# A change to a kernel

A Trainium2 kernel in raw Bass for eight cores. Each change is traced through the code before it is run; then its result is given, and at the end why.

## The inputs

From the reference program:

~~~python
kernel_name = 'mk_macaron_d1_jaxref_1024_54a90f'
def setup_inputs(seed: int = 0):
    np.random.seed(seed)
    _w = jnp.asarray
    def _L0_attn_setup():
        import jax, jax.numpy as jnp
        import numpy as np
        D_IN = 1024
        D_ATT = 1024
        D_OUT = 1024
        N, S = (8, 4096)
        key = jax.random.key(seed)
        ks = jax.random.split(key, 5)
        sc_in = 1.0 / np.sqrt(D_IN)
        sc_att = 1.0 / np.sqrt(D_ATT)
        return {'x': jax.random.normal(ks[0], (N, S, D_IN), dtype=jnp.float32), 'Wq': jax.random.normal(ks[1], (D_IN, D_ATT), dtype=jnp.float32) * sc_in, 'bq': jnp.zeros((D_ATT,), dtype=jnp.float32), 'Wk': jax.random.normal(ks[2], (D_IN, D_ATT), dtype=jnp.float32) * sc_in, 'bk': jnp.zeros((D_ATT,), dtype=jnp.float32), 'Wv': jax.random.normal(ks[3], (D_IN, D_ATT), dtype=jnp.float32) * sc_in, 'bv': jnp.zeros((D_ATT,), dtype=jnp.float32), 'Wo': jax.random.normal(ks[4], (D_ATT, D_OUT), dtype=jnp.float32) * sc_att, 'bo': jnp.zeros((D_OUT,), dtype=jnp.float32)}
    _L0_attn_in = _L0_attn_setup()
    def _L0_ffn_setup():
        import jax, jax.numpy as jnp
        import numpy as np
        D_MODEL = 1024
        key = jax.random.key(seed)
        k_x, k_w, k_a1, k_a2 = jax.random.split(key, 4)
        x = jax.random.normal(k_x, (4, 2048, D_MODEL), dtype=jnp.float32)
        weight = jax.random.normal(k_w, (D_MODEL, D_MODEL), dtype=jnp.float32) * 0.02
        aux_weight1 = jax.random.normal(k_a1, (D_MODEL, D_MODEL), dtype=jnp.float32) * 0.02
        aux_weight2 = jax.random.normal(k_a2, (D_MODEL, D_MODEL), dtype=jnp.float32) * 0.02
        bias = jnp.zeros((D_MODEL,), dtype=jnp.float32)
        return {'x': x, 'weight': weight, 'aux_weight1': aux_weight1, 'aux_weight2': aux_weight2, 'bias': bias}
    _L0_ffn_in = _L0_ffn_setup()
    _d = {
        "L0_attn_x": _L0_attn_in["x"],
        "L0_attn_Wq": _L0_attn_in["Wq"],
        "L0_attn_bq": _L0_attn_in["bq"],
        "L0_attn_Wk": _L0_attn_in["Wk"],
        "L0_attn_bk": _L0_attn_in["bk"],
        "L0_attn_Wv": _L0_attn_in["Wv"],
        "L0_attn_bv": _L0_attn_in["bv"],
        "L0_attn_Wo": _L0_attn_in["Wo"],
        "L0_attn_bo": _L0_attn_in["bo"],
        "L0_ffn_weight": _L0_ffn_in["weight"],
        "L0_ffn_aux_weight1": _L0_ffn_in["aux_weight1"],
        "L0_ffn_aux_weight2": _L0_ffn_in["aux_weight2"],
        "L0_ffn_bias": _L0_ffn_in["bias"],
    }
    _x0 = _d["L0_attn_x"]
    _d["L0_attn_x"] = jax.random.normal(jax.random.fold_in(jax.random.key(seed), 1), (32, 2048, 1024), dtype=_x0.dtype)
    del _x0
    return _d
~~~

## The kernel

This version passes the check below. Parts that the changes do not touch are left out, as marked.

~~~python
import numpy as np
import concourse.bass as bass
import concourse.mybir as mybir
from concourse.bass_utils import run_bass_kernel_spmd
F32 = mybir.dt.float32
BF16 = mybir.dt.bfloat16
AF = mybir.ActivationFunctionType
ALU = mybir.AluOpType
AX = mybir.AxisListType
NCORES = 8
SEQ_PER_CORE = 4
S_LEN = 2048
D = 1024
TILE = 512
NT = SEQ_PER_CORE * S_LEN // TILE
NB = 4 * NT
TPS = S_LEN // TILE
NCH = D // 128
NPE = 6
KLATE = 8 * NT - 8
def build_program():
    nc = bass.Bass("TRN2", target_bir_lowering=False)
    x_d = nc.dram_tensor("x", [SEQ_PER_CORE * S_LEN, D], F32, kind="ExternalInput").ap()
    wt_d = nc.dram_tensor("Wt", [D, D], F32, kind="ExternalInput").ap()
    a1_d = nc.dram_tensor("A1", [D, D], F32, kind="ExternalInput").ap()
    a2_d = nc.dram_tensor("A2", [D, D], F32, kind="ExternalInput").ap()
    wq_d = nc.dram_tensor("Wq", [D, D], F32, kind="ExternalInput").ap()
    wk_d = nc.dram_tensor("Wk", [D, D], F32, kind="ExternalInput").ap()
    wv_d = nc.dram_tensor("Wv", [D, D], F32, kind="ExternalInput").ap()
    wo_d = nc.dram_tensor("Wo", [D, D], F32, kind="ExternalInput").ap()
    bcol_d = {n: nc.dram_tensor(n, [128, NCH], F32, kind="ExternalInput").ap() for n in ("bq", "bk", "bv")}
    brow_d = {n: nc.dram_tensor(n, [D], F32, kind="ExternalInput").ap() for n in ("bo", "bfn")}
    ibf_d = nc.dram_tensor("Ibf", [128, 128], BF16, kind="ExternalInput").ap()
    out_d = nc.dram_tensor("out", [SEQ_PER_CORE * S_LEN, D], F32, kind="ExternalOutput").ap()
    y1sp = nc.dram_tensor("y1sp", [NT, 128, 4 * D], F32, kind="Internal").ap()
    u2sp = nc.dram_tensor("u2sp", [NT, 128, 4 * D], BF16, kind="Internal").ap()
    def sb(name, cols, dt=F32):
        return nc.alloc_sbuf_tensor(name, [128, cols], dt).ap()
    Mb = sb("Mb", NCH * D, BF16)
    W1 = sb("W1", NCH * D, BF16)
    W2 = sb("W2", NCH * D, BF16)
    W3 = sb("W3", NCH * D, BF16)
    XR = [sb(f"xr{i}", 4 * D) for i in range(3)]
    BF, BO = sb("BF", D), sb("BO", D)
    Tr = [sb(f"tr{i}", D) for i in range(4)]
    U = [sb(f"u{i}", D, BF16) for i in range(4)]
    UF = [sb(f"uf{i}", D, BF16) for i in range(4)]
    U2F = [sb(f"u2f{i}", 4 * D, BF16) for i in range(2)]
    ER = [sb(f"er{i}", TILE) for i in range(4)]
    RR = [sb(f"rr{i}", TILE) for i in range(4)]
    W4 = sb("W4", NCH * D, BF16)
    ibf = sb("ibf", 128, BF16)
    bcol = {n: sb(n + "_s", NCH) for n in ("bq", "bk", "bv")}
# ... lines 54 to 58 left out
    rs = {n: [sb(f"rs{n}_{i}", 3) for i in range(4)] for n in (1, 2)}
# ... lines 60 to 64 left out
    PP = [nc.alloc_psum_tensor(f"pp{i}", [128, D], F32).ap() for i in range(4)]
    HB = [PP[i // 2][:, 512 * (i % 2): 512 * (i % 2) + 512] for i in range(8)]
    psT = [HB[6 + i].bitcast(BF16) for i in range(2)]
    sem = nc.alloc_semaphore
    s_ibf, s_bcol, s_bf, s_bo = sem("s_ibf"), sem("s_bcol"), sem("s_bf"), sem("s_bo")
    s_w1 = [[sem(f"s_w1_{h}_{c}") for c in range(NCH)] for h in range(3)]
    s_a2 = [sem(f"s_a2_{c}") for c in range(NCH)]
    s_wk, s_wv, s_wq, s_wo = sem("s_wk"), sem("s_wv"), sem("s_wq"), sem("s_wo")
    s_x = [sem(f"s_x{i}") for i in range(3)]
# ... lines 74 to 80 left out
    s_u2t = [sem(f"s_u2t{i}") for i in range(4)]
    s_u3t = [sem(f"s_u3t{i}") for i in range(4)]
    p_pt, p_m, p_t1, p_f1, p_k, p_v = (sem(n) for n in ("p_pt", "p_m", "p_t1", "p_f1", "p_k", "p_v"))
    p_q, p_o, p_f2, p_last = (sem(n) for n in ("p_q", "p_o", "p_f2", "p_last"))
    a_nb = sem("a_nb")
    a_pt, a_m, a_t1, a_th1, a_n2, a_kr = (sem(n) for n in ("a_pt", "a_m", "a_t1", "a_th1", "a_n2", "a_kr"))
    a_q, a_ln, a_w, a_g, a_th2 = (sem(n) for n in ("a_q", "a_ln", "a_w", "a_g", "a_th2"))
    v_pt, v_m = sem("v_pt"), sem("v_m")
    v_const, v_s1, v_n1, v_b1, v_y1, v_s2, v_kv, v_sum = (
        sem(n) for n in ("v_const", "v_s1", "v_n1", "v_b1", "v_y1", "v_s2", "v_kv", "v_sum"))
    v_qf, v_V, v_bo, v_y2, v_s3, v_bf, v_out, v_last = (
        sem(n) for n in ("v_qf", "v_V", "v_bo", "v_y2", "v_s3", "v_bf", "v_out", "v_last"))
    g_r1, g_r2, g_n3 = sem("g_r1"), sem("g_r2"), sem("g_n3")
    def yslot(k):
        return (k + 1) % 3
    OPAIR = [PP[3], PP[2], PP[1], PP[3]]
    def qbank(k, c):
        return HB[(0, 1, 6, 7)[c % 4] if k == 0 else (1, 4, 6, 2, 4, 7, 1, 6)[c]]
# ... lines 99 to 106 left out
    def U1BUF(b):
        return U[b] if b < 4 else U[b % 2]
    def F1PAIR(b):
        return PP[(1, 2, 0)[b % 3]] if b < NPE else PP[3 - 3 * (b % 2)]
    def turned1(b):
        return 16 * ((b - NPE) // 4 + 1)
    def kbank(c):
        return PP[1 + c % 2][:, 0:512]
    def vbank(c):
        return PP[1 + c % 2][:, 512:1024]
    def sync_program(s):
        s.dma_start(out=ibf, in_=ibf_d).then_inc(s_ibf, 16)
        for n in ("bq", "bk", "bv"):
            s.dma_start(out=bcol[n], in_=bcol_d[n]).then_inc(s_bcol, 16)
        def load_x(k):
            s.dma_start(out=XR[k % 3].rearrange("p (sb d) -> p sb d", d=D),
                        in_=x_d[k * TILE:(k + 1) * TILE, :].rearrange("(sb p) d -> p sb d", p=128),
                        ).then_inc(s_x[k % 3], 16)
        for c in range(NCH):
            s.wait_ge(s_w1[2][c], 16)
        load_x(0)
        s.dma_start(out=BF, in_=brow_d["bfn"].partition_broadcast(128)).then_inc(s_bf, 16)
        for c in range(NCH):
            s.wait_ge(s_a2[c], 16)
        load_x(1)
        s.wait_ge(s_wv, 16)
        load_x(2)
        s.dma_start(out=BO, in_=brow_d["bo"].partition_broadcast(128)).then_inc(s_bo, 16)
        for k in range(NT):
            s.wait_ge(v_y1, 4 * (k + 1))
            s.dma_start(out=y1sp[k], in_=XR[k % 3]).then_inc(s_y1st[k % 3], 16)
            if k == NT - 1:
                s.wait_ge(s_u2st[0], 16)
                for i in range(2):
                    s.dma_start(out=Q0F[i], in_=u2sp[0][:, 2 * D * i: 2 * D * i + 2 * D]).then_inc(s_q0f, 16)
            for q in range(4):
                s.wait_ge(s_u2t[q], 16 * (k + 1))
            s.dma_start(out=u2sp[k], in_=U2F[k % 2]).then_inc(s_u2st[k % 2], 16)
            if k + 3 < NT:
                s.wait_ge(s_y1st[k % 3], 16 * (k // 3 + 1))
                s.wait_ge(a_n2, 4 * (k + 1))
                load_x(k + 3)
        def load_y1(k):
            s.dma_start(out=XR[yslot(k)], in_=y1sp[k]).then_inc(s_y1ld[yslot(k)], 16)
        def load_u2(k):
            s.dma_start(out=U2F[k % 2], in_=u2sp[k]).then_inc(s_u2ld[k % 2], 16)
        for i in range(3):
            s.wait_ge(s_y1st[i], 16 * ((NT + 2 - i) // 3))
        for i in range(2):
            s.wait_ge(s_u2st[i], 16 * (NT // 2))
        s.wait_ge(a_n2, NB)
        load_y1(0)
        load_y1(1)
        s.wait_ge(p_v, 8 * NT)
# ... lines 161 to 187 left out
    def gpsimd_program(g):
        def load_chunk(dst, src, c, done, lo=0, hi=D):
            g.dma_start(out=dst[:, D * c + lo: D * c + hi], in_=src[128 * c: 128 * c + 128, lo:hi]).then_inc(done, 16)
        def load(dst, src, done):
            g.dma_start(out=dst.rearrange("p (c d) -> p c d", d=D),
                        in_=src.rearrange("(c p) d -> p c d", p=128)).then_inc(done, 16)
        for c in range(NCH):
            load_chunk(W2, a1_d, c, s_w1[0][c], 0, 512)
            load_chunk(W1, wt_d, c, s_w1[0][c], 0, 512)
        for c in range(NCH):
            load_chunk(W2, a1_d, c, s_w1[1][c], 512, D)
        for c in range(NCH):
            load_chunk(W1, wt_d, c, s_w1[2][c], 512, D)
        for c in range(NCH):
            load_chunk(W3, a2_d, c, s_a2[c])
        g.wait_ge(v_const, 1)
        def rstd_ln1(b):
            r = rs[1][b % 4]
            g.wait_ge(v_s1, b + 1)
            if b >= 4:
                g.wait_ge(v_n1, b - 3)
            g.tensor_tensor(out=r[:, 1:2], in0=r[:, 0:1], in1=c_mhalf, op=ALU.pow).then_inc(g_r1, 1)
        def rstd_ln2(b):
            r = rs[2][b % 4]
            g.wait_ge(v_s2, b + 1)
            if b >= 4:
                g.wait_ge(a_n2, b - 3)
            g.tensor_tensor(out=r[:, 1:2], in0=r[:, 0:1], in1=c_mhalf, op=ALU.pow).then_inc(g_r2, 1)
        for b in range(4):
            rstd_ln1(b)
        g.wait_ge(p_pt, 16)
        g.wait_ge(s_x[1], 16)
        load(W1, wk_d, s_wk)
        load(W2, wv_d, s_wv)
        rstd_ln1(4)
        rstd_ln1(5)
        for b in range(4):
            rstd_ln2(b)
        rstd_ln1(6)
        rstd_ln2(4)
        rstd_ln1(7)
        rstd_ln2(5)
        rstd_ln1(8)
        g.wait_ge(p_m, 8)
        for j in range(NB):
            if j + 9 < NB:
                rstd_ln1(j + 9)
            if j + 6 < NB:
                rstd_ln2(j + 6)
            if 8 <= j < 8 + NCH:
                load_chunk(W3, wq_d, j - 8, s_wq)
            elif 8 + NCH <= j < 8 + 2 * NCH:
                load_chunk(W4, wo_d, j - 8 - NCH, s_wo)
        def norm3(b):
            m, r = mv[2][b % 4], rs[2][b % 4]
            g.wait_ge(v_s3, b + 1)
            g.tensor_scalar(out=r[:, 0:1], in0=m[:, 1:2], scalar1=1e-5, scalar2=None, op0=ALU.add)
            g.tensor_scalar(out=r[:, 2:3], in0=m[:, 0:1], scalar1=-1.0, scalar2=None, op0=ALU.mult)
            g.drain()
            g.tensor_tensor(out=r[:, 1:2], in0=r[:, 0:1], in1=c_mhalf, op=ALU.pow)
            g.drain()
            if b >= 4:
                g.wait_ge(s_u3t[b % 4], 16 * (b // 4))
            g.tensor_scalar(out=U[b % 4], in0=XR[yslot(b // 4)][:, D * (b % 4): D * (b % 4) + D], scalar1=r[:, 2:3],
                            scalar2=r[:, 1:2], op0=ALU.add, op1=ALU.mult).then_inc(g_n3, 1)
        g.wait_ge(a_n2, NB)
        for q in range(4):
            g.wait_ge(s_u1t[q], turned1(NB - 4 + q))
            g.wait_ge(s_u2t[q], 16 * (NB // 4))
        for b in range(NB):
            norm3(b)
    def tensor_program(t):
        def p_matmuls(mlo, h, loaded, count):
            for c in range(NCH):
                if loaded is not None:
                    t.wait_ge(loaded[c], count)
                for m in range(mlo, mlo + 4):
                    if h == 1 and c == 0:
                        if m % 2 == 0:
                            t.wait_ge(a_pt, m // 2 + 1)
                        else:
                            t.wait_ge(v_pt, m // 2 + 1)
                    ins = t.matmul(out=HB[m], lhsT=W2[:, D * c + 128 * m: D * c + 128 * m + 128],
                                   rhs=W1[:, D * c + 512 * h: D * c + 512 * h + 512],
                                   start=(c == 0), stop=(c == NCH - 1))
                    if c == NCH - 1:
                        ins.then_inc(p_pt, 1)
        p_matmuls(0, 0, s_w1[0], 32)
        p_matmuls(4, 0, s_w1[1], 16)
        p_matmuls(0, 1, s_w1[2], 16)
        p_matmuls(4, 1, None, 0)
        def m_matmul(m, h, c, bank):
            return t.matmul(out=bank, lhsT=W4[:, D * c + 128 * m: D * c + 128 * m + 128],
                            rhs=W3[:, D * c + 512 * h: D * c + 512 * h + 512],
                            start=(c == 0), stop=(c == NCH - 1))
        for c in range(NCH):
            t.wait_ge(s_a2[c], 16)
            for m in range(4):
                if c == 0:
                    t.wait_ge(a_pt, 5 + m)
                    t.wait_ge(v_pt, 5 + m)
                for h in range(2):
                    ins = m_matmul(m, h, c, HB[2 * m + h])
                if c == NCH - 1:
                    ins.then_inc(p_m, 1)
        def chunk_matmul(bank, w, c, fm):
            for d in range(NCH):
                ins = t.matmul(out=bank, lhsT=w[:, D * d + 128 * c: D * d + 128 * c + 128],
                               rhs=fm[:, TILE * d: TILE * d + TILE], start=(d == 0), stop=(d == NCH - 1))
            return ins
        def ffn1(b):
            if b >= NPE + 2:
                t.wait_ge(v_b1, b - 1)
            elif b == NPE + 1:
                t.wait_ge(v_b1, NPE)
            elif b == NPE:
                t.wait_ge(a_t1, NPE)
            elif b >= 3:
                t.wait_ge(v_b1, b - 2)
            if b < NPE:
                t.wait_ge(a_t1, b + 1)
            else:
                t.wait_ge(s_u1t[b % 4], turned1(b))
            for h in range(2):
                for c in range(NCH):
                    if b == 0 and h == 0 and c == 0:
                        t.wait_ge(v_m, 4)
                    if b == 0 and h == 0:
                        t.wait_ge(a_m, max(c + 1, 6))
                    ins = t.matmul(out=F1PAIR(b)[:, 512 * h: 512 * h + 512],
                                   lhsT=UF[b % 4][:, 128 * c: 128 * c + 128],
                                   rhs=Mb[:, D * c + 512 * h: D * c + 512 * h + 512],
                                   start=(c == 0), stop=(c == NCH - 1))
            ins.then_inc(p_f1, 1)
        def k_chunk(k, c):
            if c == 0:
                for q in range(4):
                    t.wait_ge(s_u2t[q], 16 * (k + 1))
            n = 8 * k + c
            if n >= 2:
                t.wait_ge(a_kr, n - 1)
            else:
                t.wait_ge(v_b1, 4 + n)
            chunk_matmul(kbank(c), W1, c, U2F[k % 2]).then_inc(p_k, 1)
        def v_chunk(k, c):
            n = 8 * k + c
            if n >= 2:
                t.wait_ge(v_kv, n - 1)
            chunk_matmul(vbank(c), W2, c, U2F[k % 2]).then_inc(p_v, 1)
        def m_rows(m):
            if m == 7:
                t.wait_ge(a_m, 5)
            else:
                t.wait_ge(a_m, m - 3)
                t.wait_ge(v_m, m - 3)
            for h in range(2):
                for c in range(NCH):
                    ins = m_matmul(m, h, c, PP[(m - 4) % 3][:, 512 * h: 512 * h + 512])
            ins.then_inc(p_m, 1)
        def u1_transpose(b):
            if b == 0:
                t.wait_ge(s_ibf, 16)
                t.wait_ge(a_m, 4)
            elif b == 1:
                t.wait_ge(v_m, 4)
            else:
                t.wait_ge(a_t1, b - 1)
            t.wait_ge(v_n1, b + 1)
            for c in range(NCH):
                ins = t.transpose(out=psT[b % 2][:, 128 * c: 128 * c + 128], in_=U1BUF(b)[:, 128 * c: 128 * c + 128],
                                  identity=ibf)
            ins.then_inc(p_t1, 1)
        m_rows(4)
        m_rows(5)
        u1_transpose(0)
        m_rows(6)
# ... lines 364 to 369 left out
        u1_transpose(4)
        ffn1(2)
        u1_transpose(5)
        for b in range(3, NPE):
            ffn1(b)
        def q_chunk(k, c):
            if c == 0:
                if k == 0:
# ... lines 378 to 462 left out
        for j in range(NB - 4):
            k, q = j // 4, j % 4
            k_chunk(k, 2 * q)
            if j == 0:
                t.wait_ge(s_wv, 16)
            v_chunk(k, 2 * q)
            if j + 6 < NB:
                ffn1(j + 6)
            k_chunk(k, 2 * q + 1)
            v_chunk(k, 2 * q + 1)
# ... lines 473 to 501 left out
        for q in range(4):
            ffn2(NT - 1, q)
    def scalar_program(a):
        for h in range(2):
            for m in range(0, NCH, 2):
                a.wait_ge(p_pt, 8 * h + m + 1)
                a.activation(out=W4[:, D * m + 512 * h: D * m + 512 * h + 512], in_=HB[m],
                             func=AF.Copy).then_inc(a_pt, 1)
        def u1_turn(b):
            a.wait_ge(v_n1, b + 1)
            a.wait_ge(p_f1, b - 3)
            a.dma_start(out=UF[b % 4].rearrange("p (c t) -> p c t", t=128), in_=U1BUF(b),
                        transpose=True).then_inc(s_u1t[b % 4], 16)
# ... lines 515 to 517 left out
        def m_out(m):
            a.wait_ge(p_m, m + 1)
            a.activation(out=Mb[:, D * m: D * m + D], in_=PP[(m - 4) % 3], func=AF.Copy).then_inc(a_m, 1)
        def u1_out(b):
            a.wait_ge(p_t1, b + 1)
            if b >= 4:
                a.wait_ge(p_f1, b - 3)
            a.activation(out=UF[b % 4], in_=psT[b % 2], func=AF.Copy).then_inc(a_t1, 1)
        def tanh1(b):
            a.wait_ge(v_b1, b + 1)
            a.activation(out=Tr[b % 4], in_=Tr[b % 4], func=AF.Tanh).then_inc(a_th1, 1)
        def norm2(b):
            a.wait_ge(g_r2, b + 1)
            if b >= 2:
                a.wait_ge(s_u2t[(b - 2) % 4], 16 * ((b - 2) // 4 + 1))
            else:
                a.wait_ge(p_t1, b + 3)
            a.activation(out=nb[b % 4], in_=rs[2][b % 4][:, 2:3], func=AF.Copy,
                         scale=rs[2][b % 4][:, 1:2]).then_inc(a_nb, 1)
            a.wait_ge(a_nb, b + 1)
            a.activation(out=U[2 + b % 2], in_=XR[(b // 4) % 3][:, D * (b % 4): D * (b % 4) + D], func=AF.Identity,
                         bias=nb[b % 4], scale=rs[2][b % 4][:, 1:2]).then_inc(a_n2, 1)
        def u2_turn(b):
            k = b // 4
            a.wait_ge(a_n2, b + 1)
            if k >= 2 and b % 4 == 0:
                a.wait_ge(p_v, 8 * (k - 1))
                a.wait_ge(s_u2st[k % 2], 16 * (k // 2))
            fm = U2F[k % 2].rearrange("p (c t) -> p c t", t=TILE)
            a.dma_start(out=fm[:, :, 128 * (b % 4): 128 * (b % 4) + 128], in_=U[2 + b % 2],
                        transpose=True).then_inc(s_u2t[b % 4], 16)
        def k_out(k, c):
            n = 8 * k + c
            a.wait_ge(p_k, n + 1)
            if n >= KLATE:
                a.wait_ge(v_kv, n - 1)
            elif n >= 4:
                a.wait_ge(v_kv, n - 3)
            a.activation(out=ER[kslot(n)], in_=kbank(c), func=AF.Exp, bias=bcol["bk"][:, c:c + 1], scale=1.0)
            a.activation(out=RR[kslot(n)], in_=kbank(c), func=AF.Relu, bias=bcol["bk"][:, c:c + 1],
                         scale=1.0).then_inc(a_kr, 1)
# ... lines 559 to 567 left out
        u1_out(4)
        tanh1(1)
        u1_out(5)
        norm2(0)
        u2_turn(0)
        tanh1(2)
        norm2(1)
        u2_turn(1)
        tanh1(3)
        norm2(2)
        u2_turn(2)
        norm2(3)
        u2_turn(3)
        tanh1(4)
        u1_turn(6)
        tanh1(5)
        u1_turn(7)
        norm2(4)
        u2_turn(4)
        def q_out(k, c):
            n = 8 * k + c
            a.wait_ge(p_q, n + 1)
            if k == 0:
                if c < 2:
                    a.wait_ge(v_kv, KLATE)
                else:
                    a.wait_ge(v_V, c - 1)
            else:
                a.wait_ge(v_kv, 8 * NT)
                a.wait_ge(v_V, n - 3)
            a.activation(out=ER[qslot(n)], in_=qbank(k, c), func=AF.Exp, bias=bcol["bq"][:, c:c + 1], scale=1.0)
            a.activation(out=RR[qslot(n)], in_=qbank(k, c), func=AF.Relu, bias=bcol["bq"][:, c:c + 1],
                         scale=1.0).then_inc(a_q, 1)
# ... lines 601 to 618 left out
        def u3_turn(b):
            a.wait_ge(g_n3, b + 1)
            a.wait_ge(p_f1, NB)
            if b >= 4:
                a.wait_ge(p_f2, b - 3)
            a.dma_start(out=UF[b % 4].rearrange("p (c t) -> p c t", t=128), in_=U[b % 4],
                        transpose=True).then_inc(s_u3t[b % 4], 16)
        a.wait_ge(s_bcol, 48)
        for j in range(NB - 4):
            k, q = j // 4, j % 4
            k_out(k, 2 * q)
            if j + 8 < NB:
                u1_turn(j + 8)
            if j + 5 < NB:
                norm2(j + 5)
            if j + 6 < NB:
                tanh1(j + 6)
            k_out(k, 2 * q + 1)
            if j + 5 < NB:
                u2_turn(j + 5)
        a.wait_ge(v_sum, 1)
        q_out(0, 0)
        k_out(NT - 1, 0)
# ... lines 642 to 720 left out
        for h in range(2):
            a.wait_ge(v_bf, NB + h)
            a.activation(out=Tf[3][:, 512 * h: 512 * h + 512], in_=Tf[3][:, 512 * h: 512 * h + 512],
                         func=AF.Tanh).then_inc(a_th2, 1)
    def vector_program(v):
        v.memset(c_mhalf, -0.5)
        v.memset(c_eps6, 1e-6).then_inc(v_const, 1)
        for h in range(2):
            for m in range(1, NCH, 2):
                v.wait_ge(p_pt, 8 * h + m + 1)
                v.tensor_copy(out=W4[:, D * m + 512 * h: D * m + 512 * h + 512], in_=HB[m]).then_inc(v_pt, 1)
        def moments(rows, w, m):
            v.bn_stats(out=w[:, 0:6], in_=rows[:, 0:512])
            v.bn_stats(out=w[:, 6:12], in_=rows[:, 512:1024])
            v.drain()
            return v.bn_aggr(out=m, in_=w)
        def xrows(b):
            return XR[(b // 4) % 3][:, D * (b % 4): D * (b % 4) + D]
        def yrows(b):
            return XR[yslot(b // 4)][:, D * (b % 4): D * (b % 4) + D]
        def stats1(b):
            if b % 4 == 0:
                v.wait_ge(s_x[(b // 4) % 3], 16 * (b // 12 + 1))
            v.wait_ge(v_s1, b)
            moments(xrows(b), bst[0], mv[1][b % 4])
            v.drain()
            v.tensor_scalar(out=rs[1][b % 4][:, 0:1], in0=mv[1][b % 4][:, 1:2], scalar1=1e-5, scalar2=None,
                            op0=ALU.add).then_inc(v_s1, 1)
        def norm1(b):
            v.wait_ge(g_r1, b + 1)
            if b >= NPE + 2:
                v.wait_ge(s_u1t[(b - 2) % 4], turned1(b - 2))
            elif b >= 6:
                v.wait_ge(p_t1, b - 1)
            elif b >= 4:
                v.wait_ge(p_t1, b - 3)
            v.tensor_scalar(out=U1BUF(b), in0=xrows(b), scalar1=mv[1][b % 4][:, 0:1], scalar2=rs[1][b % 4][:, 1:2],
                            op0=ALU.subtract, op1=ALU.mult).then_inc(v_n1, 1)
        def bias1(b):
            v.wait_ge(p_f1, b + 1)
            v.tensor_tensor(out=Tr[b % 4], in0=F1PAIR(b), in1=BF, op=ALU.add).then_inc(v_b1, 1)
        def resid1(b):
            v.wait_ge(a_th1, b + 1)
            v.scalar_tensor_tensor(out=xrows(b), in0=Tr[b % 4], scalar=0.5, in1=xrows(b),
                                   op0=ALU.mult, op1=ALU.add).then_inc(v_y1, 1)
        def stats2(b):
            if b >= 4:
                v.wait_ge(a_n2, b - 3)
            v.wait_ge(v_y1, b + 1)
            v.wait_ge(v_s2, b)
            moments(xrows(b), bst[1], mv[2][b % 4])
            v.drain()
            v.tensor_scalar(out=rs[2][b % 4][:, 2:3], in0=mv[2][b % 4][:, 0:1], scalar1=-1.0, scalar2=None, op0=ALU.mult)
            v.tensor_scalar(out=rs[2][b % 4][:, 0:1], in0=mv[2][b % 4][:, 1:2], scalar1=1e-5, scalar2=None,
                            op0=ALU.add).then_inc(v_s2, 1)
        def k_feature(k, c):
            n = 8 * k + c
            v.wait_ge(a_kr, n + 1)
            v.scalar_tensor_tensor(out=ER[kslot(n)], in0=ER[kslot(n)], scalar=1.0, in1=RR[kslot(n)],
                                   op0=ALU.min, op1=ALU.add, accum_out=KsumP[:, n:n + 1])
            v.drain()
        def kv_product(k, c):
            n = 8 * k + c
            v.wait_ge(p_v, n + 1)
            v.scalar_tensor_tensor(out=RR[kslot(n)], in0=vbank(c), scalar=1.0, in1=ER[kslot(n)],
                                   op0=ALU.mult, op1=ALU.mult, accum_out=KVP[:, n:n + 1]).then_inc(v_kv, 1)
        def sequence_sums(i):
# ... lines 788 to 795 left out
            v.tensor_tensor(out=bvK, in0=bcol["bv"], in1=Ks, op=ALU.mult)
            v.drain()
            v.tensor_tensor(out=KVs, in0=KVs, in1=bvK, op=ALU.add).then_inc(v_sum, 1)
        stats1(0)
        stats1(1)
        for m in range(4):
            v.wait_ge(p_m, m + 1)
            v.tensor_copy(out=Mb[:, D * m + 512: D * m + D], in_=HB[2 * m + 1]).then_inc(v_m, 1)
        norm1(0)
        norm1(1)
        stats1(2)
        stats1(3)
        norm1(2)
        norm1(3)
        stats1(4)
        norm1(4)
        stats1(5)
        norm1(5)
        v.wait_ge(s_bf, 16)
        v.wait_ge(s_bcol, 48)
        bias1(0)
        bias1(1)
        resid1(0)
        stats2(0)
        bias1(2)
        resid1(1)
        stats2(1)
        bias1(3)
        resid1(2)
        stats2(2)
        resid1(3)
        stats2(3)
        bias1(4)
        stats1(6)
        resid1(4)
        norm1(6)
        stats2(4)
        bias1(5)
        stats1(7)
        resid1(5)
        norm1(7)
        stats2(5)
        stats1(8)
        def q_feature(k, c):
            n = 8 * k + c
            v.wait_ge(a_q, n + 1)
            v.scalar_tensor_tensor(out=ER[qslot(n)], in0=ER[qslot(n)], scalar=1.0, in1=RR[qslot(n)],
                                   op0=ALU.min, op1=ALU.add).then_inc(v_qf, 1)
        def attend(k, c):
            n = 8 * k + c
# ... lines 846 to 879 left out
        def resid3(b):
            v.wait_ge(a_th2, b + 1)
            v.wait_ge(g_n3, b + 1)
            v.scalar_tensor_tensor(out=yrows(b), in0=Tf[b % 4], scalar=0.5, in1=yrows(b),
                                   op0=ALU.mult, op1=ALU.add).then_inc(v_out, 1)
        for j in range(NB - 4):
            k, q = j // 4, j % 4
            if j + 8 < NB:
                norm1(j + 8)
            k_feature(k, 2 * q)
            kv_product(k, 2 * q)
            if j + 6 < NB:
                bias1(j + 6)
            if j + 9 < NB:
                stats1(j + 9)
            if j + 6 < NB:
                resid1(j + 6)
            k_feature(k, 2 * q + 1)
            kv_product(k, 2 * q + 1)
            if j + 6 < NB:
                stats2(j + 6)
            if j % 16 == 15:
                sequence_sums(j // 16)
        v.wait_ge(v_sum, 1)
# ... lines 904 to 1024 left out
def kernel(L0_attn_x, L0_attn_Wq, L0_attn_bq, L0_attn_Wk, L0_attn_bk,
# ... lines 1026 to 1033 left out
    W = np.asarray(L0_ffn_weight, np.float32)
# ... lines 1035 to 1059 left out
~~~

## The check

Each version is built for the chip and then run in the instruction-level simulator with its race detector on. The run must end, and the outputs must be finite and agree with the reference within bounds. A version can fail by a data race, a semaphore race, a deadlock, NaN or inf, wrong values, a read of memory that it has not written, or a refusal by the build. The simulator fills memory that was never written with NaN and refuses most reads of bytes that still belong to an earlier tile.

## Change 1, to the kernel above

~~~diff
--- before.py
+++ after.py
@@ -16,7 +16,7 @@
 NB = 4 * NT
 TPS = S_LEN // TILE
 NCH = D // 128
-NPE = 6
+NPE = 7
 KLATE = 8 * NT - 8
 def build_program():
     nc = bass.Bass("TRN2", target_bir_lowering=False)
@@ -65,9 +65,15 @@
     PP = [nc.alloc_psum_tensor(f"pp{i}", [128, D], F32).ap() for i in range(4)]
     HB = [PP[i // 2][:, 512 * (i % 2): 512 * (i % 2) + 512] for i in range(8)]
     psT = [HB[6 + i].bitcast(BF16) for i in range(2)]
+    A1F = [XR[c // 4][:, D * (c % 4): D * (c % 4) + D] for c in range(NCH)]
+    WT0F = [XR[2][:, 512 * c: 512 * c + 512] for c in range(NCH)]
+    WT1F = Tr
+    A2F = [XR[2 - c // 4][:, D * (c % 4): D * (c % 4) + D] for c in range(NCH)]
     sem = nc.alloc_semaphore
     s_ibf, s_bcol, s_bf, s_bo = sem("s_ibf"), sem("s_bcol"), sem("s_bf"), sem("s_bo")
-    s_w1 = [[sem(f"s_w1_{h}_{c}") for c in range(NCH)] for h in range(3)]
+    s_a1 = [sem(f"s_a1_{c}") for c in range(NCH)]
+    s_wt0 = [sem(f"s_wt0_{c}") for c in range(NCH)]
+    s_wt1 = [sem(f"s_wt1_{i}") for i in range(4)]
     s_a2 = [sem(f"s_a2_{c}") for c in range(NCH)]
     s_wk, s_wv, s_wq, s_wo = sem("s_wk"), sem("s_wv"), sem("s_wq"), sem("s_wo")
     s_x = [sem(f"s_x{i}") for i in range(3)]
@@ -83,6 +89,8 @@
     p_pt, p_m, p_t1, p_f1, p_k, p_v = (sem(n) for n in ("p_pt", "p_m", "p_t1", "p_f1", "p_k", "p_v"))
     p_q, p_o, p_f2, p_last = (sem(n) for n in ("p_q", "p_o", "p_f2", "p_last"))
     a_nb = sem("a_nb")
+    a_cast, v_cast = sem("a_cast"), sem("v_cast")
+    p_t2, a_t2, g_n2 = sem("p_t2"), sem("a_t2"), sem("g_n2")
     a_pt, a_m, a_t1, a_th1, a_n2, a_kr = (sem(n) for n in ("a_pt", "a_m", "a_t1", "a_th1", "a_n2", "a_kr"))
     a_q, a_ln, a_w, a_g, a_th2 = (sem(n) for n in ("a_q", "a_ln", "a_w", "a_g", "a_th2"))
     v_pt, v_m = sem("v_pt"), sem("v_m")
@@ -111,23 +119,46 @@
     def turned1(b):
         return 16 * ((b - NPE) // 4 + 1)
     def kbank(c):
-        return PP[1 + c % 2][:, 0:512]
+        return PP[2 - c % 2][:, 0:512]
     def vbank(c):
-        return PP[1 + c % 2][:, 512:1024]
+        return PP[2 - c % 2][:, 512:1024]
+    ACT_A2, DVE_A2 = (0, 2, 4, 6), (1, 3, 5, 7)
+    def due(lead, j):
+        return range(lead(j - 1) + 1, min(lead(j) + 1, NB))
+    def lead_n1(j):
+        return j + 7 if j < 7 else j + 8
+    def lead_s1(j):
+        return j + 8 if j < 6 else j + 9
+    def lead_s2(j):
+        return j + 5 if j < 1 else j + 6
+    def lead_n2(j):
+        return j + 4 if j < 2 else j + 5
     def sync_program(s):
-        s.dma_start(out=ibf, in_=ibf_d).then_inc(s_ibf, 16)
-        for n in ("bq", "bk", "bv"):
-            s.dma_start(out=bcol[n], in_=bcol_d[n]).then_inc(s_bcol, 16)
         def load_x(k):
             s.dma_start(out=XR[k % 3].rearrange("p (sb d) -> p sb d", d=D),
                         in_=x_d[k * TILE:(k + 1) * TILE, :].rearrange("(sb p) d -> p sb d", p=128),
                         ).then_inc(s_x[k % 3], 16)
         for c in range(NCH):
-            s.wait_ge(s_w1[2][c], 16)
+            s.dma_start(out=A1F[c], in_=a1_d[128 * c: 128 * c + 128, :]).then_inc(s_a1[c], 16)
+            s.dma_start(out=WT0F[c], in_=wt_d[128 * c: 128 * c + 128, 0:512]).then_inc(s_wt0[c], 16)
+        for i in range(4):
+            s.dma_start(out=WT1F[i].rearrange("p (c d) -> p c d", d=512),
+                        in_=wt_d[256 * i: 256 * i + 256, 512:D].rearrange("(c p) d -> p c d", p=128),
+                        ).then_inc(s_wt1[i], 16)
+        for c in range(NCH):
+            if c < 4:
+                s.wait_ge(v_cast, 4 * c + 3)
+            else:
+                s.wait_ge(a_cast, c + 1)
+                s.wait_ge(v_cast, 2 * c + 2)
+            s.dma_start(out=A2F[c], in_=a2_d[128 * c: 128 * c + 128, :]).then_inc(s_a2[c], 16)
+        s.dma_start(out=ibf, in_=ibf_d).then_inc(s_ibf, 16)
+        for n in ("bq", "bk", "bv"):
+            s.dma_start(out=bcol[n], in_=bcol_d[n]).then_inc(s_bcol, 16)
         load_x(0)
         s.dma_start(out=BF, in_=brow_d["bfn"].partition_broadcast(128)).then_inc(s_bf, 16)
-        for c in range(NCH):
-            s.wait_ge(s_a2[c], 16)
+        s.wait_ge(a_cast, NCH + 4)
+        s.wait_ge(v_cast, 2 * NCH + 8)
         load_x(1)
         s.wait_ge(s_wv, 16)
         load_x(2)
@@ -139,12 +170,18 @@
                 s.wait_ge(s_u2st[0], 16)
                 for i in range(2):
                     s.dma_start(out=Q0F[i], in_=u2sp[0][:, 2 * D * i: 2 * D * i + 2 * D]).then_inc(s_q0f, 16)
-            for q in range(4):
-                s.wait_ge(s_u2t[q], 16 * (k + 1))
+            if k == 0:
+                s.wait_ge(a_t2, 4)
+            else:
+                for q in range(4):
+                    s.wait_ge(s_u2t[q], 16 * k)
             s.dma_start(out=u2sp[k], in_=U2F[k % 2]).then_inc(s_u2st[k % 2], 16)
             if k + 3 < NT:
                 s.wait_ge(s_y1st[k % 3], 16 * (k // 3 + 1))
-                s.wait_ge(a_n2, 4 * (k + 1))
+                if k == 0:
+                    s.wait_ge(g_n2, 4)
+                else:
+                    s.wait_ge(a_n2, 4 * k)
                 load_x(k + 3)
         def load_y1(k):
             s.dma_start(out=XR[yslot(k)], in_=y1sp[k]).then_inc(s_y1ld[yslot(k)], 16)
@@ -154,7 +191,7 @@
             s.wait_ge(s_y1st[i], 16 * ((NT + 2 - i) // 3))
         for i in range(2):
             s.wait_ge(s_u2st[i], 16 * (NT // 2))
-        s.wait_ge(a_n2, NB)
+        s.wait_ge(a_n2, NB - 4)
         load_y1(0)
         load_y1(1)
         s.wait_ge(p_v, 8 * NT)
@@ -191,16 +228,10 @@
         def load(dst, src, done):
             g.dma_start(out=dst.rearrange("p (c d) -> p c d", d=D),
                         in_=src.rearrange("(c p) d -> p c d", p=128)).then_inc(done, 16)
-        for c in range(NCH):
-            load_chunk(W2, a1_d, c, s_w1[0][c], 0, 512)
-            load_chunk(W1, wt_d, c, s_w1[0][c], 0, 512)
-        for c in range(NCH):
-            load_chunk(W2, a1_d, c, s_w1[1][c], 512, D)
-        for c in range(NCH):
-            load_chunk(W1, wt_d, c, s_w1[2][c], 512, D)
-        for c in range(NCH):
-            load_chunk(W3, a2_d, c, s_a2[c])
         g.wait_ge(v_const, 1)
+        g.wait_ge(p_pt, 16)
+        load(W1, wk_d, s_wk)
+        load(W2, wv_d, s_wv)
         def rstd_ln1(b):
             r = rs[1][b % 4]
             g.wait_ge(v_s1, b + 1)
@@ -210,30 +241,43 @@
         def rstd_ln2(b):
             r = rs[2][b % 4]
             g.wait_ge(v_s2, b + 1)
-            if b >= 4:
-                g.wait_ge(a_n2, b - 3)
+            if 4 <= b < 8:
+                g.wait_ge(g_n2, b - 3)
+            elif b >= 8:
+                g.wait_ge(a_n2, b - 7)
             g.tensor_tensor(out=r[:, 1:2], in0=r[:, 0:1], in1=c_mhalf, op=ALU.pow).then_inc(g_r2, 1)
-        for b in range(4):
-            rstd_ln1(b)
-        g.wait_ge(p_pt, 16)
-        g.wait_ge(s_x[1], 16)
-        load(W1, wk_d, s_wk)
-        load(W2, wv_d, s_wv)
+        def norm2_first(b):
+            if b < 2:
+                g.wait_ge(p_t1, b + 3)
+            else:
+                g.wait_ge(p_t2, b - 1)
+            g.wait_ge(g_r2, b + 1)
+            g.tensor_scalar(out=U[2 + b % 2], in0=XR[0][:, D * b: D * b + D], scalar1=rs[2][b][:, 2:3],
+                            scalar2=rs[2][b][:, 1:2], op0=ALU.add, op1=ALU.mult).then_inc(g_n2, 1)
+        rstd_ln1(0)
+        rstd_ln1(1)
+        rstd_ln1(2)
+        rstd_ln1(3)
         rstd_ln1(4)
         rstd_ln1(5)
-        for b in range(4):
-            rstd_ln2(b)
         rstd_ln1(6)
+        rstd_ln1(7)
+        rstd_ln2(0)
+        norm2_first(0)
+        rstd_ln2(1)
+        norm2_first(1)
+        rstd_ln2(2)
+        norm2_first(2)
+        rstd_ln2(3)
+        norm2_first(3)
         rstd_ln2(4)
-        rstd_ln1(7)
+        rstd_ln1(8)
         rstd_ln2(5)
-        rstd_ln1(8)
-        g.wait_ge(p_m, 8)
-        for j in range(NB):
-            if j + 9 < NB:
-                rstd_ln1(j + 9)
-            if j + 6 < NB:
-                rstd_ln2(j + 6)
+        for j in range(1, NB):
+            for b in due(lead_s1, j):
+                rstd_ln1(b)
+            for b in due(lead_s2, j):
+                rstd_ln2(b)
             if 8 <= j < 8 + NCH:
                 load_chunk(W3, wq_d, j - 8, s_wq)
             elif 8 + NCH <= j < 8 + 2 * NCH:
@@ -250,18 +294,23 @@
                 g.wait_ge(s_u3t[b % 4], 16 * (b // 4))
             g.tensor_scalar(out=U[b % 4], in0=XR[yslot(b // 4)][:, D * (b % 4): D * (b % 4) + D], scalar1=r[:, 2:3],
                             scalar2=r[:, 1:2], op0=ALU.add, op1=ALU.mult).then_inc(g_n3, 1)
-        g.wait_ge(a_n2, NB)
+        g.wait_ge(a_n2, NB - 4)
         for q in range(4):
             g.wait_ge(s_u1t[q], turned1(NB - 4 + q))
-            g.wait_ge(s_u2t[q], 16 * (NB // 4))
+            g.wait_ge(s_u2t[q], 16 * (NB // 4 - 1))
         for b in range(NB):
             norm3(b)
     def tensor_program(t):
-        def p_matmuls(mlo, h, loaded, count):
+        def p_matmuls(h):
             for c in range(NCH):
-                if loaded is not None:
-                    t.wait_ge(loaded[c], count)
-                for m in range(mlo, mlo + 4):
+                if h == 0:
+                    t.wait_ge(a_cast, c + 1)
+                    t.wait_ge(v_cast, 2 * c + 1)
+                elif c % 2 == 0:
+                    t.wait_ge(v_cast, 2 * NCH + 1 + c // 2)
+                for m in range(NCH):
+                    if h == 0 and m == 4:
+                        t.wait_ge(v_cast, 2 * c + 2)
                     if h == 1 and c == 0:
                         if m % 2 == 0:
                             t.wait_ge(a_pt, m // 2 + 1)
@@ -272,16 +321,17 @@
                                    start=(c == 0), stop=(c == NCH - 1))
                     if c == NCH - 1:
                         ins.then_inc(p_pt, 1)
-        p_matmuls(0, 0, s_w1[0], 32)
-        p_matmuls(4, 0, s_w1[1], 16)
-        p_matmuls(0, 1, s_w1[2], 16)
-        p_matmuls(4, 1, None, 0)
+        p_matmuls(0)
+        p_matmuls(1)
         def m_matmul(m, h, c, bank):
             return t.matmul(out=bank, lhsT=W4[:, D * c + 128 * m: D * c + 128 * m + 128],
                             rhs=W3[:, D * c + 512 * h: D * c + 512 * h + 512],
                             start=(c == 0), stop=(c == NCH - 1))
         for c in range(NCH):
-            t.wait_ge(s_a2[c], 16)
+            if c in ACT_A2:
+                t.wait_ge(a_cast, NCH + 1 + c // 2)
+            else:
+                t.wait_ge(v_cast, 2 * NCH + 5 + c // 2)
             for m in range(4):
                 if c == 0:
                     t.wait_ge(a_pt, 5 + m)
@@ -295,13 +345,14 @@
                 ins = t.matmul(out=bank, lhsT=w[:, D * d + 128 * c: D * d + 128 * c + 128],
                                rhs=fm[:, TILE * d: TILE * d + TILE], start=(d == 0), stop=(d == NCH - 1))
             return ins
-        def ffn1(b):
+        def ffn1(b, between=None):
             if b >= NPE + 2:
                 t.wait_ge(v_b1, b - 1)
             elif b == NPE + 1:
-                t.wait_ge(v_b1, NPE)
+                t.wait_ge(a_t1, NPE)
+                t.wait_ge(a_t2, 4)
             elif b == NPE:
-                t.wait_ge(a_t1, NPE)
+                t.wait_ge(v_b1, NPE - 1)
             elif b >= 3:
                 t.wait_ge(v_b1, b - 2)
             if b < NPE:
@@ -318,16 +369,22 @@
                                    lhsT=UF[b % 4][:, 128 * c: 128 * c + 128],
                                    rhs=Mb[:, D * c + 512 * h: D * c + 512 * h + 512],
                                    start=(c == 0), stop=(c == NCH - 1))
-            ins.then_inc(p_f1, 1)
+                if h == 1:
+                    ins.then_inc(p_f1, 1)
+                elif between is not None:
+                    u2_transpose(between)
         def k_chunk(k, c):
             if c == 0:
-                for q in range(4):
-                    t.wait_ge(s_u2t[q], 16 * (k + 1))
+                if k == 0:
+                    t.wait_ge(a_t2, 4)
+                else:
+                    for q in range(4):
+                        t.wait_ge(s_u2t[q], 16 * k)
             n = 8 * k + c
             if n >= 2:
                 t.wait_ge(a_kr, n - 1)
             else:
-                t.wait_ge(v_b1, 4 + n)
+                t.wait_ge(v_b1, 5 + 2 * n)
             chunk_matmul(kbank(c), W1, c, U2F[k % 2]).then_inc(p_k, 1)
         def v_chunk(k, c):
             n = 8 * k + c
@@ -357,6 +414,16 @@
                 ins = t.transpose(out=psT[b % 2][:, 128 * c: 128 * c + 128], in_=U1BUF(b)[:, 128 * c: 128 * c + 128],
                                   identity=ibf)
             ins.then_inc(p_t1, 1)
+        def u2_transpose(q):
+            t.wait_ge(g_n2, q + 1)
+            if q < 2:
+                t.wait_ge(a_t1, NPE - 1 + q)
+            else:
+                t.wait_ge(a_t2, q - 1)
+            for c in range(NCH):
+                ins = t.transpose(out=psT[(NPE + q) % 2][:, 128 * c: 128 * c + 128],
+                                  in_=U[2 + q % 2][:, 128 * c: 128 * c + 128], identity=ibf)
+            ins.then_inc(p_t2, 1)
         m_rows(4)
         m_rows(5)
         u1_transpose(0)
@@ -370,8 +437,14 @@
         u1_transpose(4)
         ffn1(2)
         u1_transpose(5)
-        for b in range(3, NPE):
-            ffn1(b)
+        ffn1(3)
+        u1_transpose(6)
+        u2_transpose(0)
+        ffn1(4)
+        u2_transpose(1)
+        ffn1(5)
+        u2_transpose(2)
+        ffn1(6, between=3)
         def q_chunk(k, c):
             if c == 0:
                 if k == 0:
@@ -466,7 +539,7 @@
             if j == 0:
                 t.wait_ge(s_wv, 16)
             v_chunk(k, 2 * q)
-            if j + 6 < NB:
+            if 1 <= j < NB - 6:
                 ffn1(j + 6)
             k_chunk(k, 2 * q + 1)
             v_chunk(k, 2 * q + 1)
@@ -502,11 +575,23 @@
         for q in range(4):
             ffn2(NT - 1, q)
     def scalar_program(a):
-        for h in range(2):
-            for m in range(0, NCH, 2):
-                a.wait_ge(p_pt, 8 * h + m + 1)
-                a.activation(out=W4[:, D * m + 512 * h: D * m + 512 * h + 512], in_=HB[m],
-                             func=AF.Copy).then_inc(a_pt, 1)
+        for c in range(NCH):
+            a.wait_ge(s_a1[c], 16)
+            a.activation(out=W2[:, D * c: D * c + 512], in_=A1F[c][:, 0:512], func=AF.Copy).then_inc(a_cast, 1)
+        def p_out(m, h):
+            a.wait_ge(p_pt, 8 * h + m + 1)
+            a.activation(out=W4[:, D * m + 512 * h: D * m + 512 * h + 512], in_=HB[m], func=AF.Copy).then_inc(a_pt, 1)
+        def a2_cast(c):
+            a.wait_ge(s_a2[c], 16)
+            a.activation(out=W3[:, D * c: D * c + D], in_=A2F[c], func=AF.Copy).then_inc(a_cast, 1)
+        for m in range(0, NCH, 2):
+            p_out(m, 0)
+        a2_cast(0)
+        a2_cast(2)
+        for m in range(0, NCH, 2):
+            p_out(m, 1)
+        a2_cast(4)
+        a2_cast(6)
         def u1_turn(b):
             a.wait_ge(v_n1, b + 1)
             a.wait_ge(p_f1, b - 3)
@@ -528,24 +613,28 @@
             a.activation(out=Tr[b % 4], in_=Tr[b % 4], func=AF.Tanh).then_inc(a_th1, 1)
         def norm2(b):
             a.wait_ge(g_r2, b + 1)
-            if b >= 2:
-                a.wait_ge(s_u2t[(b - 2) % 4], 16 * ((b - 2) // 4 + 1))
-            else:
-                a.wait_ge(p_t1, b + 3)
+            if b >= 6:
+                a.wait_ge(s_u2t[(b - 2) % 4], 16 * ((b - 2) // 4))
+            else:
+                a.wait_ge(p_t2, b - 1)
             a.activation(out=nb[b % 4], in_=rs[2][b % 4][:, 2:3], func=AF.Copy,
                          scale=rs[2][b % 4][:, 1:2]).then_inc(a_nb, 1)
-            a.wait_ge(a_nb, b + 1)
+            a.wait_ge(a_nb, b - 3)
             a.activation(out=U[2 + b % 2], in_=XR[(b // 4) % 3][:, D * (b % 4): D * (b % 4) + D], func=AF.Identity,
                          bias=nb[b % 4], scale=rs[2][b % 4][:, 1:2]).then_inc(a_n2, 1)
         def u2_turn(b):
             k = b // 4
-            a.wait_ge(a_n2, b + 1)
+            a.wait_ge(a_n2, b - 3)
             if k >= 2 and b % 4 == 0:
                 a.wait_ge(p_v, 8 * (k - 1))
                 a.wait_ge(s_u2st[k % 2], 16 * (k // 2))
             fm = U2F[k % 2].rearrange("p (c t) -> p c t", t=TILE)
             a.dma_start(out=fm[:, :, 128 * (b % 4): 128 * (b % 4) + 128], in_=U[2 + b % 2],
                         transpose=True).then_inc(s_u2t[b % 4], 16)
+        def u2_out(q):
+            a.wait_ge(p_t2, q + 1)
+            a.activation(out=U2F[0].rearrange("p (c t) -> p c t", t=TILE)[:, :, 128 * q: 128 * q + 128],
+                         in_=psT[(NPE + q) % 2].rearrange("p (c t) -> p c t", t=128), func=AF.Copy).then_inc(a_t2, 1)
         def k_out(k, c):
             n = 8 * k + c
             a.wait_ge(p_k, n + 1)
@@ -568,22 +657,22 @@
         u1_out(4)
         tanh1(1)
         u1_out(5)
-        norm2(0)
-        u2_turn(0)
         tanh1(2)
-        norm2(1)
-        u2_turn(1)
+        u1_out(6)
+        u2_out(0)
         tanh1(3)
-        norm2(2)
-        u2_turn(2)
-        norm2(3)
-        u2_turn(3)
+        u2_out(1)
+        u1_turn(7)
         tanh1(4)
-        u1_turn(6)
+        u2_out(2)
         tanh1(5)
-        u1_turn(7)
+        u2_out(3)
+        tanh1(6)
+        a.wait_ge(s_bcol, 48)
+        k_out(0, 0)
         norm2(4)
         u2_turn(4)
+        k_out(0, 1)
         def q_out(k, c):
             n = 8 * k + c
             a.wait_ge(p_q, n + 1)
@@ -623,19 +712,18 @@
                 a.wait_ge(p_f2, b - 3)
             a.dma_start(out=UF[b % 4].rearrange("p (c t) -> p c t", t=128), in_=U[b % 4],
                         transpose=True).then_inc(s_u3t[b % 4], 16)
-        a.wait_ge(s_bcol, 48)
-        for j in range(NB - 4):
+        for j in range(1, NB - 4):
             k, q = j // 4, j % 4
             k_out(k, 2 * q)
-            if j + 8 < NB:
-                u1_turn(j + 8)
-            if j + 5 < NB:
-                norm2(j + 5)
+            for b in due(lead_n1, j):
+                u1_turn(b)
+            for b in due(lead_n2, j):
+                norm2(b)
             if j + 6 < NB:
                 tanh1(j + 6)
             k_out(k, 2 * q + 1)
-            if j + 5 < NB:
-                u2_turn(j + 5)
+            for b in due(lead_n2, j):
+                u2_turn(b)
         a.wait_ge(v_sum, 1)
         q_out(0, 0)
         k_out(NT - 1, 0)
@@ -725,10 +813,32 @@
     def vector_program(v):
         v.memset(c_mhalf, -0.5)
         v.memset(c_eps6, 1e-6).then_inc(v_const, 1)
-        for h in range(2):
-            for m in range(1, NCH, 2):
-                v.wait_ge(p_pt, 8 * h + m + 1)
-                v.tensor_copy(out=W4[:, D * m + 512 * h: D * m + 512 * h + 512], in_=HB[m]).then_inc(v_pt, 1)
+        for c in range(NCH):
+            v.wait_ge(s_wt0[c], 16)
+            v.tensor_copy(out=W1[:, D * c: D * c + 512], in_=WT0F[c]).then_inc(v_cast, 1)
+            v.wait_ge(s_a1[c], 16)
+            v.tensor_copy(out=W2[:, D * c + 512: D * c + D], in_=A1F[c][:, 512:D]).then_inc(v_cast, 1)
+        def wt1_cast(i):
+            v.wait_ge(s_wt1[i], 16)
+            v.tensor_copy(out=W1[:, 2 * D * i: 2 * D * i + 2 * D].rearrange("p (c d) -> p c d", d=D)[:, :, 512:D],
+                          in_=WT1F[i].rearrange("p (c d) -> p c d", d=512)).then_inc(v_cast, 1)
+        def p_out(m, h):
+            v.wait_ge(p_pt, 8 * h + m + 1)
+            v.tensor_copy(out=W4[:, D * m + 512 * h: D * m + 512 * h + 512], in_=HB[m]).then_inc(v_pt, 1)
+        def a2_cast(c):
+            v.wait_ge(s_a2[c], 16)
+            v.tensor_copy(out=W3[:, D * c: D * c + D], in_=A2F[c]).then_inc(v_cast, 1)
+        wt1_cast(0)
+        for m in range(1, NCH, 2):
+            p_out(m, 0)
+        for i in range(1, 4):
+            wt1_cast(i)
+        a2_cast(1)
+        a2_cast(3)
+        for m in range(1, NCH, 2):
+            p_out(m, 1)
+        a2_cast(5)
+        a2_cast(7)
         def moments(rows, w, m):
             v.bn_stats(out=w[:, 0:6], in_=rows[:, 0:512])
             v.bn_stats(out=w[:, 6:12], in_=rows[:, 512:1024])
@@ -764,8 +874,10 @@
             v.scalar_tensor_tensor(out=xrows(b), in0=Tr[b % 4], scalar=0.5, in1=xrows(b),
                                    op0=ALU.mult, op1=ALU.add).then_inc(v_y1, 1)
         def stats2(b):
-            if b >= 4:
-                v.wait_ge(a_n2, b - 3)
+            if 4 <= b < 8:
+                v.wait_ge(g_n2, b - 3)
+            elif b >= 8:
+                v.wait_ge(a_n2, b - 7)
             v.wait_ge(v_y1, b + 1)
             v.wait_ge(v_s2, b)
             moments(xrows(b), bst[1], mv[2][b % 4])
@@ -796,46 +908,57 @@
             v.tensor_tensor(out=bvK, in0=bcol["bv"], in1=Ks, op=ALU.mult)
             v.drain()
             v.tensor_tensor(out=KVs, in0=KVs, in1=bvK, op=ALU.add).then_inc(v_sum, 1)
+        def m_out(m):
+            v.wait_ge(p_m, m + 1)
+            v.tensor_copy(out=Mb[:, D * m + 512: D * m + D], in_=HB[2 * m + 1]).then_inc(v_m, 1)
         stats1(0)
         stats1(1)
-        for m in range(4):
-            v.wait_ge(p_m, m + 1)
-            v.tensor_copy(out=Mb[:, D * m + 512: D * m + D], in_=HB[2 * m + 1]).then_inc(v_m, 1)
+        stats1(2)
+        stats1(3)
+        m_out(0)
+        m_out(1)
+        m_out(2)
+        m_out(3)
         norm1(0)
         norm1(1)
-        stats1(2)
-        stats1(3)
         norm1(2)
         norm1(3)
         stats1(4)
         norm1(4)
         stats1(5)
         norm1(5)
+        stats1(6)
+        stats1(7)
         v.wait_ge(s_bf, 16)
         v.wait_ge(s_bcol, 48)
+        v.wait_ge(v_cast, 2 * NCH + 4)
         bias1(0)
+        resid1(0)
         bias1(1)
-        resid1(0)
         stats2(0)
+        resid1(1)
         bias1(2)
-        resid1(1)
+        norm1(6)
         stats2(1)
+        resid1(2)
         bias1(3)
-        resid1(2)
         stats2(2)
         resid1(3)
+        bias1(4)
         stats2(3)
-        bias1(4)
-        stats1(6)
+        norm1(7)
+        bias1(5)
         resid1(4)
-        norm1(6)
+        bias1(6)
         stats2(4)
-        bias1(5)
-        stats1(7)
+        stats1(8)
+        k_feature(0, 0)
+        kv_product(0, 0)
         resid1(5)
-        norm1(7)
         stats2(5)
-        stats1(8)
+        k_feature(0, 1)
+        kv_product(0, 1)
+        resid1(6)
         def q_feature(k, c):
             n = 8 * k + c
             v.wait_ge(a_q, n + 1)
@@ -882,22 +1005,22 @@
             v.wait_ge(g_n3, b + 1)
             v.scalar_tensor_tensor(out=yrows(b), in0=Tf[b % 4], scalar=0.5, in1=yrows(b),
                                    op0=ALU.mult, op1=ALU.add).then_inc(v_out, 1)
-        for j in range(NB - 4):
+        for j in range(1, NB - 4):
             k, q = j // 4, j % 4
-            if j + 8 < NB:
-                norm1(j + 8)
+            for b in due(lead_n1, j):
+                norm1(b)
             k_feature(k, 2 * q)
             kv_product(k, 2 * q)
             if j + 6 < NB:
                 bias1(j + 6)
-            if j + 9 < NB:
-                stats1(j + 9)
+            for b in due(lead_s1, j):
+                stats1(b)
             if j + 6 < NB:
                 resid1(j + 6)
             k_feature(k, 2 * q + 1)
             kv_product(k, 2 * q + 1)
-            if j + 6 < NB:
-                stats2(j + 6)
+            for b in due(lead_s2, j):
+                stats2(b)
             if j % 16 == 15:
                 sequence_sums(j // 16)
         v.wait_ge(v_sum, 1)
~~~

### Trace

1. Hunks in order.
 - NPE goes 6→7.
 - A1F, WT0F, WT1F and A2F are f32 staging views over XR and Tr. New semaphores are s_a1, s_wt0, s_wt1, a_cast, v_cast, p_t2, a_t2 and g_n2; s_w1 goes.
 - kbank/vbank swap PP[1] and PP[2]; `due` and the lead functions appear.
 - sync: staged weight loads, new guards on load_x, tile 0 counts.
 - gpsimd: weight loads removed, wk/wv moved up, norm2_first added, `p_m, 8` and `s_x[1]` waits removed.
 - tensor: p_matmuls by halves, u2_transpose, ffn1 waits, k_chunk waits.
 - scalar and vector: casts, u2_out, new order, a_n2 offset by four; j loops start at 1.

2. Staging overwrites. v_cast after chunk c is 2c+1 (WT0) and 2c+2 (A1 high). A2F[c], c<4, covers XR[2] columns 1024c to 1024c+1023, which are WT0F[2c] and WT0F[2c+1]. The latter's cast is count 2(2c+1)+1 = 4c+3, which is `s.wait_ge(v_cast, 4 * c + 3)`. For c≥4 it covers A1F[c] in XR[1]; a_cast c+1 and v_cast 2c+2 are its two readers. load_x(0) follows a_cast 8 and v_cast 16, so XR[0] is free. load_x(1) and load_x(2) follow a_cast 12 and v_cast 24, all the casts there are (8+4; 16+4+4).

3. Does the cast order match the PE waits? Vector emits 16, wt1_cast(0)=17, wt1 1..3=18..20, A2 chunks 1,3,5,7=21..24. PE half 1 waits 17+c//2; M waits `2 * NCH + 5 + c // 2` = 21,22,23,24. Scalar A2 chunks 0,2,4,6 are 9..12, waited as 9+c//2. In half 0, m<4 needs W2 low (a_cast c+1) and W1 low (2c+1); m≥4 adds 2c+2. WT1 rows 256i+128c+p go to chunk 2i+c, which the [:, :, 512:D] view matches.

4. Start-up cycle? Scalar a2_cast(2) needs s_a2[2], hence v_cast 11, already in vector's first loop. Vector's a2_cast(1) and (3) come before its p_out(m,1), but PE half 1 needs only v_cast 20 and v_pt 4, both earlier. No cycle.

5. W1/W2 are overwritten by wk/wv after p_pt 16. TensorE matmuls complete in program order, and PE waited for every cast, so reads and earlier writes are covered. Tr is rewritten by bias1 on the engine that read WT1F, after `v.wait_ge(v_cast, 2 * NCH + 4)`.

6. Removed `g.wait_ge(p_m, 8)`: W3 takes wq at j=8. norm2_first(3) waited p_t2 2, and u2_transpose(1) follows ffn1(4); ffn1(0) needs a_m up to 8, hence p_m 8. The order survives. W4's load at j=16 is covered likewise.

7. U buffers with NPE=7. U1BUF(6)=U[0]: norm1(6) waits p_t1 5 (transpose 4, U[0]); norm1(7) p_t1 6; norm1(8) p_t1 7; norm1(9) waits turned1(7)=16 on s_u1t[3]. At the end, b=60,61,62 give 14 turns and b=63 gives 15, the real numbers of turns. norm2_first(0),(1) write U[2],U[3] after p_t1 3 and 4; (2),(3) after p_t2 1 and 2; norm2(4),(5) after p_t2 3 and 4; norm2(6) after s_u2t[0] ≥ 16, which is u2_turn(4).

8. PSUM. psT are HB[6], HB[7]. u2_transpose(0) uses psT[1] after a_t1 6 (u1_out(5)); (1) uses psT[0] after a_t1 7; (2) after a_t2 1; (3) after a_t2 2. ffn1(6) uses PP[1], waits v_b1 4 (bias1(3), PP[1]). ffn1(7) uses PP[0], waits v_b1 6 (bias1(5), PP[0]). ffn1(8) uses PP[3], waits a_t1 7 and a_t2 4. ffn1(9) waits v_b1 8 for PP[0]. u2_transpose(3) between the halves of ffn1(6) touches another bank, so its has_written clearing does no harm.

9. kbank swap: n=0 takes PP[2], whose last user is bias1(4), v_b1 5; n=1 takes PP[1], bias1(6), v_b1 7. `5 + 2 * n` gives both. From n=2, a_kr n-1 and v_kv n-1 free the same parity. At the tail c=7 now ends in PP[1]; the q_chunk and o_block waits are left out and that place cannot be settled. q_out for k>0 shows v_kv 8*NT.

10. Counts of a_n2: norm2(b) gives b-3. u2_turn waits b-3; rstd_ln2 and stats2 wait b-7 for b≥8 and g_n2 b-3 for 4..7; load_x(k+3) waits 4k, with g_n2 4 at k=0; the end is NB-4=60. s_u2t reaches 16k for tile k, tile 0 having a_t2 4 instead. norm2(b+2) waits out turn(b), so no two turns share a semaphore in flight.

11. Is there a cycle in the prologue? Vector resid1(1) needs tanh1(1), after u1_out(4), whose transpose precedes ffn1(2). bias1(2) needs ffn1(2); norm1(6) follows and frees transpose 6. stats2(0) frees norm2_first(0) and u2_transpose(0); rstd_ln1(7), ahead of it, needs stats1(7), before bias1(0). ACT u1_turn(7) needs norm1(7), behind bias1(4) and resid1(3): ffn1(4) and tanh1(3) are both earlier. u2_out(3) needs u2_transpose(3), needing g_n2 4 from stats2(3), earlier than norm1(7). tanh1(6) needs bias1(6), after resid1(4), which has tanh1(4). k_feature(0,0) needs k_out(0,0), right after tanh1(6). rstd_ln1(8) waits stats1(8), needing load_x(2) and so only s_wv. It closes.

12. Loop trips. j=1: norm1(8), bias1(7), stats1(9), resid1(7), stats2(6),(7); gpsimd rstd_ln1(9), rstd_ln2(6),(7); ACT u1_turn(8), norm2(5), tanh1(7). j=2: norm2(6),(7), whose turn(5) was issued at the end of j=1. j=6: stats1(14),(15), after norm1(10),(11). j=7: norm1(14),(15) wait turns 12 and 13, issued at j=5 and 6. Last: ffn1(63) at j=57, stats2(63) at 57, u2_turn(63) at 58. Every index occurs once.

13. u2_out layout: psT column 128c+t goes to U2F[0] column 512c+128q+t, as the DMA turn puts it. The Trainium skill lets ScalarE read bf16 from PSUM at element alignment, and a bf16 transpose of unit step and even length that starts on a 4-byte boundary, as here, lands in place. norm2_first reads SBUF only, so GpSimd may reach its operands, and it waits g_r2 for its own earlier write.

14. UF: u1_out(6) writes UF[2] after p_f1 3; u1_turn(7) writes UF[3] after p_f1 4. U2F[0] is next written by u2_turn(8) after p_v 8 and s_u2st[0] 16. load_x(3) into XR[0] waits y1st and g_n2 4.

15. No printed line shows a fault. The riskiest access is the k/v banks taking over PP[2] and PP[1] from ffn1(4) and ffn1(6), closed by `t.wait_ge(v_b1, 5 + 2 * n)`; what remains is the tail's unseen bank waits. The forecast is a pass.

Verdict before the run: it passes the check (chance of passing: 83 in 100).

### Result

The version passed the check.

## Why change 1 passed

A near version failed with a data race:

~~~text
RaceCondition: Single-core race (core 0)
WRITE(u0) without proper synchronization with prior op READ(u0) that updates s_u1t0 to 16, but this WRITE only waited on s_u1t0 >= 0. The prior op is SDMA packets on HWDGE queue of Activation (qActDynamicHW) engines 0,1,2,3,4,5,6,7,8,9,10,11,12,13,14,15 (#2 on engine 0).
Prior Instruction I-9012 : ACT DmaTransposeAnt out=[dt.bfloat16@uf0_set:[[1024, 128], [128, 8], [1, 128]]] in=[dt.bfloat16@u0_set:[[1024, 128], [1, 1024]]] tile_src_rows=16 tile_src_cols=128  update:S[s_u1t0]+=16
[cut]
~~~

From that version to this one:

~~~diff
--- before.py
+++ after.py
@@ -956,5 +956,4 @@
         kv_product(0, 0)
         resid1(5)
-        norm1(8)
         stats2(5)
         k_feature(0, 1)
~~~

The near version broke at U[0], which U1BUF gives to groups 0, 4, 6, 8, 10 and so on. Index 8 is the boundary between prologue and loop: the prologue issues norm1(0) to norm1(7), and `due(lead_n1, j)` starts at j=1 with range(8, 9). Each group is therefore normalised once. For U[0], norm1(8) needs only `v.wait_ge(p_t1, b - 1)`, that is 7, since transpose 6 was the last reader of U[0]; norm1(10) waits s_u1t[0] at turned1(8)=16.

The near version also issued norm1(8) in the prologue after resid1(5), so it was issued twice, the second time by the loop. The first raised v_n1 to 9, which releases u1_turn(8) (`a.wait_ge(v_n1, b + 1)`). The second writes U[0] again, and with b=8 below NPE+2=9 its branch holds no s_u1t wait. The message fits: the DMA from u0 to uf0 raises s_u1t0 to 16, and the write waited on s_u1t0 >= 0. The printed part of the message does not name the writer. It is the second norm1(8): norm1(10) waits 16, norm3 waits for the last turns, and deleting one norm1(8) call is the only difference between the failing run and the passing one.

The rule, from the code and the message: a buffer that a DMA reads needs that DMA known complete before an engine's next write to it, here by a wait on the DMA's semaphore. Deleting the prologue's `norm1(8)` leaves the loop's call as the only one, so u1_turn(8) cannot start until that write is done.

On a chip. No chip run of this version is shown, and a pass in the simulator leaves that open.

The trace in hindsight. The forecast was right. Steps 7 and 12 decide it: U[0]'s waits, and "Every index occurs once", which recounts correctly (norm1 8 at j=1, 14 and 15 at j=7, 63 at j=55). Step 15 named the k/v banks as riskiest; those waits recount as 5 and 7, while the near version broke at U[0].

Step 11 is false in "needing load_x(2) and so only s_wv": load_x(2) also stands behind a_cast 12 and v_cast 24 on the sync queue, and stats1(8) behind bias1(6) and stats2(4) on Vector. No cycle follows.

Steps 6, 8 and 11 lean on left-out start-up lines (m_out, u1_out order). Step 9's open tail, c=7 in PP[1], is settled in the simulator only.

To carry over. When a prologue and a lead-driven loop share a sequence of steps, list every index each issues and check that the boundary index occurs once; a repeat advances the count and rewrites a buffer that a released DMA may be reading.
